# A change to a kernel

A Trainium2 kernel in raw Bass. Each change is traced through the code before it is run; then its result is given, and at the end why.

## The inputs

From the reference program:

~~~python
kernel_name = 'mk_xattn_seq_d2_seqx_r2_98df86'
~~~

The reference program's inputs, by name, type and shape:

~~~text
x: float32 [16, 256, 512]
ctx_1024: float32 [16, 256, 512]
mask_BxSxS2_bk0: bool [16, 256, 256]
L0_xattn_qn_w: float32 [512]
L0_xattn_qn_b: float32 [512]
L0_xattn_cn_w: float32 [512]
L0_xattn_cn_b: float32 [512]
L0_xattn_n2_w: float32 [512]
L0_xattn_n2_b: float32 [512]
L0_xattn_q_w: float32 [512, 512]
L0_xattn_kv_w: float32 [512, 1024]
L0_xattn_proj_w: float32 [512, 512]
L0_xattn_proj_b: float32 [512]
L0_xattn_fc1_w: float32 [512, 2048]
L0_xattn_fc1_b: float32 [2048]
L0_xattn_fc2_w: float32 [2048, 512]
L0_xattn_fc2_b: float32 [512]
L1_xattn_Wq1: float32 [16, 512, 32]
L1_xattn_Wk1: float32 [16, 512, 32]
L1_xattn_Wv1: float32 [16, 512, 32]
L1_xattn_Wq2: float32 [16, 512, 32]
L1_xattn_Wk2: float32 [16, 512, 32]
L1_xattn_Wv2: float32 [16, 512, 32]
L1_xattn_ln1_g: float32 [512]
L1_xattn_ln1_b: float32 [512]
L1_xattn_ln2_g: float32 [512]
L1_xattn_ln2_b: float32 [512]
L1_xattn_ln3_g: float32 [512]
L1_xattn_ln3_b: float32 [512]
L1_xattn_fc1_w: float32 [512, 512]
L1_xattn_fc1_b: float32 [512]
L1_xattn_fc2_w: float32 [512, 512]
L1_xattn_fc2_b: float32 [512]
~~~

## The kernel

This version passes the check below. Parts that the changes do not touch are left out, as marked.

~~~python
import math
from contextlib import ExitStack
import numpy as np
import concourse.bass as bass
from concourse import mybir
F32 = mybir.dt.float32
F32R = mybir.dt.float32r
BF16 = mybir.dt.bfloat16
I32 = mybir.dt.int32
U8 = mybir.dt.uint8
ALU = mybir.AluOpType
ACT = mybir.ActivationFunctionType
AX_X = mybir.AxisListType.X
P = 128
B, S, C = 16, 256, 512
H = 16
DH = C // H
KC = C // P
HC = P // DH
TT = S // P
# ... lines 21 to 26 left out
UNITS = KC * TT * 2
# ... lines 28 to 59 left out
class Signals(dict):
# ... lines 61 to 66 left out
    def clear(self):
        self.nc.clear_and_free_semaphores(list(self.values()))
BASE = 16512
KB = 1024
SLOT = 16 * KB
# ... lines 72 to 76 left out
        self.nc, self.kind, self.at, self.end = nc, kind, start, start + size
# ... lines 78 to 87 left out
        self.half = r("half", [P, 4])
# ... lines 89 to 98 left out
OPENING, OPENED, ROOM = "opening", "opened", "room"
# ... lines 100 to 107 left out
def product(pe, out, lhs, rhs, half=None):
    last = None
    for k in range(KC) if half is None else range(KC // 2 * half, KC // 2 * (half + 1)):
        for n, (a, c) in enumerate(PASSES):
            last = pe.matmul(out, lhs(k, a), rhs(k, c), start=(k == 0 and n == 0),
                             stop=(k == KC - 1 and n == len(PASSES) - 1))
    return last
def attention_phase(nc, kind, x_src, ctx_src, mask_src, dst, mats, vecs, common, last):
    masked_ctx, causal, cross = kind == "mask", kind == "causal", kind == "cross"
    lengths = not masked_ctx
# ... lines 118 to 136 left out
    SLOTS = {"mask": (0, 1, 2, 3), "causal": (2, 0, 4), "cross": (5, 6, 7, 0, 2)}[kind]
    W = [room(SLOT * i, SLOT)(f"w{m}", [P, 2, KC, C], F32R) for m, i in enumerate(SLOTS)]
    if masked_ctx:
# ... lines 140 to 142 left out
        cT = [rest(f"cT_{part}", [P, KC, S], F32R) for part in ("hi", "lo")]
# ... lines 144 to 149 left out
        prob = r("prob", [P, 4, TT, S])
        V = r("v", [P, TT, H, DH])
        z32 = r("z32", [P, KC, S])
        probT = room(5 * SLOT, SLOT)("probT", [P, 8, 512])
# ... lines 154 to 174 left out
    else:
        xT = [rest(f"xT_{part}", [P, KC, S], F32R) for part in ("hi", "lo")]
        probT = rest("probT", [P, 8, 512])
        prob = rest("prob", [P, 4, TT, S])
# ... lines 179 to 183 left out
        V = r("v", [P, TT, H, DH])
# ... lines 185 to 207 left out
    if causal:
        cT = xT
# ... lines 210 to 214 left out
    if cross:
# ... lines 216 to 222 left out
        cT = [r(f"cT_{part}", [P, KC, S], F32R) for part in ("hi", "lo")]
# ... lines 224 to 238 left out
        x2T = [r(f"x2T_{part}", [P, KC, S], F32R) for part in ("hi", "lo")]
        hT = [r(f"hT_{part}", [P, KC, S], F32R) for part in ("hi", "lo")]
    where = dict(zip(
        {"mask": ("SC0", "SC1", "SC2", "SC3", "PT", "O", "W0", "W1"),
         "causal": ("SC0", "SC1", "W1", "O", "SC2", "SC3", "W0", "PT"),
         "cross": ("SC0", "SC1", "W0", "O", "SC2", "SC3", "W1", "PT")}[kind],
# ... lines 245 to 248 left out
    SC = [where[f"SC{i}"] for i in range(HC)]
    PT, O, W0, W1 = where["PT"], where["O"], where["W0"], where["W1"]
    HALF = C // 2
    T_BANK = (W1, O) if causal else (SC[2], SC[3], SC[2], SC[3])
    def t_bank(b, k):
        if cross and isinstance(b, int) and b == 0:
# ... lines 255 to 262 left out
    def project_bank(b, t):
        return SC[2 + t] if isinstance(b, int) and b == B else W1
# ... lines 265 to 271 stand in the diff
    def where_vecs():
        if masked_ctx:
# ... lines 274 to 280 left out
    WIDTH = (P, S) if causal else (S, S)
    FROM = (0, P) if causal else (0, S)
    def sync(sp):
        def load_rows(b, first=False):
            if not first:
                if masked_ctx and (not isinstance(b, int) or b > 1):
# ... lines 287 to 299 left out
        def rows_by_quads(b):
            if not isinstance(b, int) or b > 2:
                hold(sp, s["t_ps"], NP * (b - 1) + 2, s)
            for t in range(TT):
                at = x_src[bass.ds(b, 1), t * P:(t + 1) * P]
                for q in range(QUADS):
                    sp.dma_start(x_quads[t][q * QUAD:(q + 1) * QUAD],
                                 at[:, :, q * P:(q + 1) * P].rearrange("o (a j) c -> j (o a) c", j=QUAD)
                                 ).then_inc(s["x_quads_loaded"], IT)
        def rows_to_see(b):
            hold(sp, s["x_seen"], b, s)
            if isinstance(b, int) and b <= 2:
# ... lines 312 to 375 left out
        if cross:
# ... lines 377 to 388 left out
            sp.wait_ge(last["v_ps"], 2 * B)
# ... lines 390 to 397 left out
        def turn(b, prev=True, nxt=True, after=True, late=True):
# ... lines 399 to 434 left out
        yield from turn(0, prev=False, late=False)
        yield from turn(1, late=False)
# ... lines 437 to 443 left out
        yield from turn(B, nxt=False, after=False)
# ... lines 445 to 450 left out
    def gpsimd(pool):
        def constants():
# ... lines 453 to 457 left out
            pool.affine_select(out=by_head, in_=by_head, compare_op=ALU.is_ge, fill=0.0, base=0,
                               pattern=[[-DH, HC], [0, DH]], channel_multiplier=1).then_inc(s["head_chain"], 1)
            pool.wait_ge(s["head_chain"], 2)
            pool.affine_select(out=by_head, in_=by_head, compare_op=ALU.is_ge, fill=0.0, base=DH - 1,
                               pattern=[[DH, HC], [0, DH]], channel_multiplier=-1).then_inc(s["head_chain"], 1)
# ... lines 463 to 465 left out
        if masked_ctx:
            pool.memset(ident[:], 0.0).then_inc(s["pool_chain"], 1)
            pool.memset(common.half[:], -0.5).then_inc(s["pool_chain"], 1)
# ... lines 469 to 479 left out
        def normalise(b):
            pool.wait_ge(s["var_ready"], b + 1)
            pool.tensor_tensor(rstd[:], rstd[:], common.half[:], ALU.pow).then_inc(s["rstd_ready"], 1)
# ... lines 483 to 488 left out
        def gain(b, k):
            hold(pool, s["t_ps"], NP * b + k + 1, s)
            at = 2 * (k // 2)
# ... lines 492 to 507 left out
        def matrix_hi(i):
            pool.wait_ge(s[f"stage_loaded{i}"], IT)
            for k in range(KC):
                pool.tensor_copy(W[i][:, 0, k], raw[i][:, k]).then_inc(s["w_hi_done"], 1)
# ... lines 512 to 527 left out
        def power(b, i):
            n = n_norms * (b - 1) + i + 1
            pool.wait_ge(s["lnvar"], n)
            pool.tensor_tensor(rstd[i][:], rstd[i][:], common.half[:, 0:TT], ALU.pow).then_inc(s["lnrstd"], 1)
# ... lines 532 to 561 left out
        def turn(b, prev=True, cur=True, nxt=True):
# ... lines 563 to 601 left out
            if not cur:
                pool.wait_ge(s["end_var"], 1)
                pool.tensor_tensor(rstd[0][:], rstd[0][:], common.half[:, 0:TT], ALU.pow).then_inc(s["end_rstd"], 1)
# ... lines 605 to 630 left out
        if masked_ctx:
            half = common.half[:, 0:TT]
            pool.wait_ge(s["first_var"], 1)
            pool.tensor_tensor(rstd[:, 0:TT], rstd[:, 0:TT], half, ALU.pow).then_inc(s["first_rstd"], 1)
# ... lines 635 to 637 left out
            pool.tensor_tensor(rstd[:, TT:], rstd[:, TT:], half, ALU.pow).then_inc(s["rstd_ready"], 1)
# ... lines 639 to 665 left out
        yield from turn(0, prev=False)
# ... lines 667 to 670 left out
        if lengths:
# ... lines 672 to 674 left out
        yield from turn(B, cur=False, nxt=False)
# ... lines 676 to 678 left out
    def scalar(act):
        def matrix_hi(i, quarters=range(KC)):
            act.wait_ge(s[f"stage_loaded{i}"], IT)
            for k in quarters:
                act.activation(W[i][:, 0, k], raw[i][:, k], ACT.Copy, scale=-SCALE if i == 0 else 1.0
                               ).then_inc(s["w_hi_done"], 1)
        def turned(b, k):
            act.wait_ge(s["t_ps"], NP * b + k + 1)
            if masked_ctx:
                at = 2 * (k // 2)
                for i in range(2):
                    ch = 2 * (k % 2) + i
                    ins = act.activation(t32[k // 2][:, k % 2, i, :], turned_rows(b, k)[:, i], ACT.Identity,
                                         scale=wcol[:, at, ch:ch + 1], bias=wcol[:, at + 1, ch:ch + 1])
                ins.then_inc(s["t_act"], 1)
                return
            if causal and k == 1 and (not isinstance(b, int) or b > 0):
                act.wait_ge(s["v_ps"], 2 * b)
            to = (xT if k < 2 else cT)[0][:, 2 * (k % 2):2 * (k % 2) + 2, :]
            act.activation(to, turned_rows(b, k), ACT.Copy).then_inc(s["t_hi"], 1)
        def qk(b, c):
            n = KC * b + c + 1
            act.wait_ge(s["qk_ps"], n)
            if c >= 2 or not isinstance(b, int) or b > 0:
                act.wait_ge(s["s_ready"], n - 2)
            elif cross:
                act.wait_ge(last["s_ready"], KC * B + c - 1)
# ... lines 706 to 717 stand in the diff
            c, h = u // HC, u % HC
            for qt in range(TT):
                w = WIDTH[qt]
                ins = act.activation(prob[:, u % 4, qt, 0:w], SC[h][:, FROM[qt]:FROM[qt] + w], ACT.Exp,
                                     bias=low[:, u % 4, qt:qt + 1], scale=-1.0,
                                     accum_out=sums[:, c // 2, qt, HC * (c % 2) + h:HC * (c % 2) + h + 1])
            ins.then_inc(s["exp_done"], 1)
        def copy(b, u):
            c = u // HC
            act.wait_ge(s["pt_ready"], UNITS * b + u + 1)
# ... lines 728 to 734 stand in the diff
        def attended(b, c, n=1):
            act.wait_ge(s["av_done"], KC * b + c + n)
            act.wait_ge(s["nan_done"], KC * b + c + n)
            for i in range(n):
                at = S * ((c + i) % 2)
                act.activation(OT[(c + i) % 2][:], O[:, at:at + S], ACT.Identity,
                               bias=nan0[:, (c + i) % KC:(c + i) % KC + 1]).then_inc(s["ot_done"], 1)
        def post_hi(b, p):
# ... lines 743 to 748 left out
            else:
                act.wait_ge(s["z_done"], KC * (b - 1) + 2 * p + 3)
                if p == 0 and (not isinstance(b, int) or b > 1):
                    act.wait_ge(s["proj_ps"], TT * (b - 1))
                ins = act.activation(zT[0][:, 2 * p:2 * p + 2, :], z32[:, 2 * p:2 * p + 2, :], ACT.Copy)
# ... lines 754 to 759 left out
        def relu(b, p):
# ... lines 761 to 764 left out
                ins = act.activation(h32[:, m, :], (W0 if p else W1)[:, i * S:(i + 1) * S], ACT.Relu,
                                     bias=f1c[:, m:m + 1])
# ... lines 767 to 777 stand in the diff
                copy(b, 0)
                copy(b, 1)
# ... lines 780 to 787 left out
            if prev:
                values(b, 1)
            if not nxt:
                yield ROOM
            for u in (4, 5, 6):
                exps(b, u)
            exps(b, 7)
            qk(b, 2)
# ... lines 796 to 802 left out
            if not prev:
                values(b, 1)
            if not nxt:
                yield ROOM
            for u in (8, 9, 10):
                exps(b, u)
            pair_kept(b, 0)
            exps(b, 11)
            qk(b, 3)
# ... lines 812 to 817 left out
            for u in (12, 13, 14):
                exps(b, u)
            exps(b, 15)
            if not prev:
                matrix_hi(3)
            if nxt:
                qk(b + 1, 0)
            copy(b, 12)
            copy(b, 13)
            copy(b, 14)
            post_hi(b + 1, 0)
# ... lines 829 to 854 stand in the diff
                copy(b, 2)
                qk(b, 2)
# ... lines 857 to 859 left out
                if first:
                    yield ROOM
# ... lines 862 to 889 stand in the diff
                exps(b, 8)
# ... lines 891 to 898 stand in the diff
                copy(b, 8)
                if first:
# ... lines 901 to 905 left out
            if nxt:
                qk(b + 1, 0)
            if cur:
# ... lines 909 to 913 left out
                exps(b, 12)
                exps(b, 13)
                exps(b, 14)
                if not nxt:
                    attended(b, 2)
                exps(b, 15)
# ... lines 920 to 923 left out
            if cur and nxt:
                copy(b, 14)
                qk(b + 1, 1)
            elif cur:
# ... lines 928 to 935 left out
        def cross_turn(b, prev, cur, nxt):
            if prev:
                copy(b, -1)
            if cur and prev:
                for u in (0, 1, 2):
                    exps(b, u)
            if prev:
                attended(b, -2, 2)
            if cur:
                exps(b, 3)
                qk(b, 2)
                copy(b, 0)
                copy(b, 1)
                copy(b, 2)
                values(b, 0)
# ... lines 951 to 964 stand in the diff
                values(b, 1)
            if prev:
                post_hi(b, 0)
# ... lines 968 to 973 stand in the diff
                if nxt and not prev:
# ... lines 975 to 982 stand in the diff
            if cur:
# ... lines 984 to 993 left out
            if cur:
                if not prev:
                    copy(b, 11)
                exps(b, 12)
                exps(b, 13)
                exps(b, 14)
                if not nxt:
                    attended(b, 2)
                if nxt and not prev:
                    qk(b + 1, 0)
                exps(b, 15)
            if nxt and prev:
                qk(b + 1, 0)
# ... lines 1007 to 1011 left out
            if nxt:
                qk(b + 1, 1)
# ... lines 1014 to 1082 left out
    def vector(dve):
# ... lines 1084 to 1162 left out
        def turned(b, k):
            dst_t = (xT if k < 2 else cT)
            sl = slice(2 * (k % 2), 2 * (k % 2) + 2)
            if masked_ctx:
                dve.wait_ge(s["t_hi"], NP * b + k + 1)
                dve.tensor_tensor(dst_t[1][:, sl, :], t32[k // 2][:, k % 2], dst_t[0][:, sl, :].bitcast(F32),
                                  ALU.subtract).then_inc(s["t_lo"], 1)
                return
            dve.wait_ge(s["t_hi"], NP * b + k + 1)
            dve.tensor_tensor(dst_t[1][:, sl, :], turned_rows(b, k), dst_t[0][:, sl, :].bitcast(F32), ALU.subtract
                              ).then_inc(s["t_lo"], 1)
# ... lines 1174 to 1179 left out
        def cuts(b, c):
# ... lines 1181 to 1183 left out
            dve.tensor_scalar(cut[:, c % 2, :], PT[:, 0:S], 0.0, None, ALU.not_equal, ALU.add,
                              accum_out=lens[:, one]).then_inc(s["len_ready"], 1)
            dve.wait_ge(s["len_ready"], n)
# ... lines 1187 to 1191 left out
        def mask_floats(b):
            dve.wait_ge(s["m_loaded"], IT * (b + 1))
            if not isinstance(b, int) or b > 0:
                dve.wait_ge(s["masked"], UNITS * b)
# ... lines 1196 to 1199 left out
        def masks_and_minima(b, u):
# ... lines 1201 to 1205 left out
            if cross:
                dve.wait_ge(s["s_ready"], KC * b + c + 1)
                ins = dve.tensor_reduce(low[:, u % 4, :], SC[h][:].rearrange("p (t k) -> p t k", t=TT), AX_X,
                                        ALU.min)
            else:
                for qt in range(TT):
                    at = slice(FROM[qt], FROM[qt] + WIDTH[qt])
                    extra = tri[:, at] if causal else mask[:, qt, :]
                    ins = dve.tensor_tensor_reduce(SC[h][:, at], SC[h][:, at], extra, 1.0, F32_MAX, ALU.add,
                                                   ALU.min, low[:, u % 4, qt:qt + 1])
            ins.then_inc(s["masked"], 1)
        def over_sums(b, p):
            dve.wait_ge(s["exp_done"], UNITS * b + 2 * HC * (p + 1))
            chain.done(dve.reciprocal(rs[:], sums[:, p]))
            chain.wait()
            dve.tensor_copy(rs32[:], rs[:].unsqueeze(3).to_broadcast([P, TT, 2 * HC, DH])).then_inc(s["rs_done"], 1)
        def normed(b, p):
            dve.wait_ge(s["z_ps"], 2 * b + p + 1)
            at = 2 * (p % 2)
            dve.tensor_tensor(z32[:, at:at + 2, :], OT[:].rearrange("p (c s) -> p c s", c=2),
                              O[:].rearrange("p (c s) -> p c s", c=2), ALU.mult).then_inc(s["z_done"], 2)
        def attended(b, c, n=1):
            dve.wait_ge(s["z_ps"], KC * b + c + n)
            c = c % KC
            some, at = slice(HC * (c % 2), HC * (c % 2 + n)), S * (c % 2)
            own = rs[:, :, some]
            chain.done(dve.reciprocal(own, sums[:, c // 2, :, some]))
            chain.wait()
            chain.done(dve.tensor_tensor(own, own, m_cur[:].unsqueeze(2).to_broadcast([P, TT, HC * n]), ALU.mult))
            chain.wait()
            dve.tensor_tensor(z[:, :, c * P:(c + n) * P].rearrange("p t (h d) -> p t h d", h=HC * n),
                              O[:, at:at + n * S].rearrange("p (t h d) -> p t h d", t=TT, h=HC * n),
                              own.unsqueeze(3).to_broadcast([P, TT, HC * n, DH]), ALU.mult).then_inc(s["z_done"], n)
# ... lines 1239 to 1245 left out
        def normed_rows(b, res=res):
            dve.wait_ge(s["lnrstd"], 2 * (b - 1) + 1)
            for t in range(TT):
# ... lines 1249 to 1254 stand in the diff
            chain.done(dve.tensor_scalar(shift[:], raw[3][:, 0], gb_col[:, 1, 0:1], None, ALU.mult))
            for k in range(1, KC):
# ... lines 1257 to 1324 left out
        def mask_turn(b, prev, cur, nxt, after=True):
# ... lines 1326 to 1392 left out
            elif nxt:
# ... lines 1394 to 1396 left out
        def causal_turn(b, prev, cur, nxt):
# ... lines 1398 to 1409 left out
            elif not cur:
# ... lines 1411 to 1413 left out
            elif prev:
# ... lines 1415 to 1433 left out
                yield ROOM
                yield ROOM
# ... lines 1436 to 1441 stand in the diff
                turned(b + 1, 1)
            else:
# ... lines 1444 to 1480 left out
        def cross_turn(b, prev, cur, nxt, after):
# ... lines 1482 to 1498 left out
            if prev:
                row_stats()
# ... lines 1501 to 1512 stand in the diff
                turned(b + 1, 0)
            if prev:
# ... lines 1515 to 1574 left out
        def last_sums():
            dve.wait_ge(s["exp_done"], UNITS * B)
            own = rs[:, :, HC:]
# ... lines 1578 to 1648 left out
        def turn(b, prev=True, cur=True, nxt=True, after=True):
# ... lines 1650 to 1659 left out
        if masked_ctx:
            front(0)
            dve.wait_ge(s["columns_ps"], 1)
            dve.tensor_copy(wcol[:].rearrange("p v k -> p k v"),
                            PT[:, 0:4 * KC].rearrange("p (k v) -> p k v", k=KC)).then_inc(s["columns_ready"], 1)
# ... lines 1665 to 1734 left out
        yield from turn(0, prev=False)
# ... lines 1736 to 1745 left out
        yield from turn(B, cur=False, nxt=False)
        if cross:
            dve.sem_inc(common.s["past_cross"], 1)
    def tensor(pe):
        def turn_over(b, k):
            src = x_in if k < 2 else c_in
            if k % 2 == 0:
                if masked_ctx and k == 0 and isinstance(b, int) and b == 0:
                    pe.wait_ge(s["first_ready"], TT)
                elif masked_ctx:
                    pe.wait_ge(s["x_ready"], 4 * b + k + 2)
                elif k == 0:
# ... lines 1758 to 1760 left out
            for i in range(2):
                ch = 2 * (k % 2) + i
                for t in range(TT):
                    tile = (src[:, t].rearrange("p (f k) -> p k f", k=KC)[:, ch] if spread(0)
# ... lines 1765 to 1776 stand in the diff
                           lambda k, p: xT[p][:, k, :], half)
        def keys(b, c, half=None):
            ins = product(pe, QK_BANK[:, S:2 * S], lambda k, a: W[1][:, a, k, c * P:(c + 1) * P],
                          lambda k, p: cT[p][:, k, :], half)
            if half != 0:
                ins.then_inc(s["qk_ps"], 1)
        def energies0(b, c):
            n = KC * b + c + 1
            pe.wait_ge(s["e0_in"], n)
            if c > 0:
                turned_free(b, c - 1)
            elif not isinstance(b, int) or b > 0:
                turned_free(b - 1, KC - 1)
            if c == 1 and isinstance(b, int) and b == 0:
                pe.wait_ge(s["len_ready"], 1)
            for n, (a, p) in enumerate(PASSES):
                ins = pe.matmul(PT[:, 0:S], Q0[:, a, :], QK[:, c % 2, 2 + p, :], start=(n == 0), stop=(n == 2))
            ins.then_inc(s["e0_ps"], 1)
        def scores(b, c):
            n = KC * b + c + 1
            r = c % 2
            pe.wait_ge(s["qk_lo"], n)
            if lengths:
# ... lines 1800 to 1806 stand in the diff
                    for h in range(HC):
                        own = slice(h * DH, (h + 1) * DH)
                        ins = pe.matmul(SC[h][:, at], QK[own, r, 1 - a, qt * P:(qt + 1) * P],
                                        QK[own, r, 2 + p, 0:WIDTH[qt]], start=(m == 0),
                                        stop=(masked_ctx and m == 2))
                if lengths:
                    for h in range(HC):
                        own = slice(h * DH, (h + 1) * DH)
                        ins = pe.matmul(SC[h][:, at], ones[own, :], cut[own, r, 0:WIDTH[qt]],
                                        start=False, stop=True)
            ins.then_inc(s["s_ready"], 1)
        def turn_probs(b, u):
# ... lines 1819 to 1834 stand in the diff
        def attend(b, c, n=1):
# ... lines 1836 to 1843 stand in the diff
                    for h in range(HC):
                        ins = pe.matmul(O[h * DH:(h + 1) * DH, at + q0:at + S], V[:, kt, HC * (c % KC) + h, :],
                                        probT[:, (HC * c + h) % 8, kt * S:kt * S + S - q0],
                                        start=(kt == 0), stop=(kt == 1))
                ins.then_inc(s["av_done"], 1)
        def attended(b, c, n=1):
            pe.wait_ge(s["ot_done"], KC * b + c + n)
            for i in range(n):
                for qt in range(TT):
                    at = S * (c % 2) + (n * qt + i) * P
                    ins = pe.transpose(O[:, at:at + P], OT[(c + i) % 2][:, qt * P:(qt + 1) * P], ident[:])
            ins.then_inc(s["z_ps"], n)
        def turn_sums(b, p):
            pe.wait_ge(s["rs_done"], 2 * b + p + 1)
            pe.wait_ge(s["ot_done"], 2 * b + p + 1)
            for i in range(2):
                for qt in range(TT):
                    ins = pe.transpose(O[:, i * S + qt * P:i * S + (qt + 1) * P],
                                       rs32[:, qt, HC * i:HC * (i + 1)].rearrange("p h d -> p (h d)"), ident[:])
# ... lines 1863 to 1871 left out
        def project(b, t, half):
            ins = product(pe, project_bank(b, t)[:], lambda k, a: zT[a][:, k, t * P:(t + 1) * P],
                          lambda k, p: W[3][:, p, k, :], half)
            if half:
                ins.then_inc(s["proj_ps"], 1)
        def feed1(b, p, halves=(0, 1)):
            for i in halves:
                m = 2 * p + i
                if p == 0 and i == 0:
                    for half in range(2):
                        pe.wait_ge(s["post_lo"], 2 * (b - 1) + half + 1)
                        product(pe, W1[:, 0:S], lambda k, a: W[3][:, a, k, 0:P], lambda k, q: x2T[q][:, k, :], half)
                    continue
                ins = product(pe, (W0 if p else W1)[:, i * S:(i + 1) * S],
# ... lines 1886 to 1888 left out
        def feed2(b, t):
            product(pe, W0[:], lambda k, a: hT[a][:, k, t * P:(t + 1) * P],
                    lambda k, p: W[4][:, p, k, :]).then_inc(s["proj_ps"], 1)
        def cross_end(b):
# ... lines 1893 to 1899 left out
            for half in range(2):
                pe.wait_ge(s["post_hi"], 2 * (b - 1) + half + 1)
# ... lines 1902 to 1912 left out
            for t in range(TT):
                for k in range(KC):
                    if t == 0:
                        pe.wait_ge(s["f1_lo"], 2 * (b - 1) + k + 1)
                    for n, (a, p) in enumerate(PASSES):
                        ins = pe.matmul(SC[t][:], hT[a][:, k, t * P:(t + 1) * P], W[4][:, p, k, :],
# ... lines 1919 to 1935 left out
        def scores_taken(b, u):
            pe.wait_ge(s["exp_done"], UNITS * b + u + 1)
# ... lines 1938 to 1947 left out
        def mask_turn(b, prev, cur, nxt):
            if prev:
# ... lines 1950 to 1953 left out
                keys(b, 1)
            turn_probs(b, 0)
# ... lines 1956 to 1967 stand in the diff
            queries(b, 2)
            keys(b, 2)
            turn_probs(b, 4)
            turn_probs(b, 5)
            if prev:
# ... lines 1973 to 1979 stand in the diff
                yield ROOM
            if prev:
                project(b, 0, 1)
            else:
                values(b, 1, 1)
# ... lines 1985 to 1990 left out
            queries(b, 3).then_inc(s["x_left"], 1)
            keys(b, 3)
# ... lines 1993 to 1999 stand in the diff
                yield ROOM
            if prev:
# ... lines 2002 to 2008 left out
            if nxt and prev:
# ... lines 2010 to 2013 left out
                keys(b + 1, 0)
            elif nxt:
# ... lines 2016 to 2020 left out
            if nxt and not prev:
                pe.wait_ge(s["t_lo"], NP * (b + 2))
                keys(b + 1, 0)
            if nxt:
                if prev:
                    pe.wait_ge(s["proj_read"], TT * b + 1)
# ... lines 2027 to 2033 stand in the diff
            else:
                yield ROOM
            turn_probs(b, 15)
        def causal_turn(b, prev, cur, nxt):
# ... lines 2038 to 2055 left out
            keys(b, 2, 0)
            turn_probs(b, 1)
# ... lines 2058 to 2064 stand in the diff
            turn_probs(b, 3)
            scores(b, 1)
            if not nxt:
# ... lines 2068 to 2086 stand in the diff
            if not nxt:
                yield ROOM
# ... lines 2089 to 2101 left out
            turn_probs(b, 8)
            if nxt:
# ... lines 2104 to 2110 stand in the diff
            else:
                yield ROOM
# ... lines 2113 to 2117 left out
                pe.wait_ge(s["qk_lo"], KC * (b + 1) + 1)
                queries(b + 1, 1)
# ... lines 2120 to 2138 stand in the diff
                values(b + 1, 0, 1)
        def cross_turn(b, prev, cur, nxt):
            if prev:
# ... lines 2142 to 2146 left out
                keys(b, 2)
                turn_probs(b, 0)
            if cur and prev:
                energies0(b, 1)
                pe.wait_ge(s["proj_read"], TT * (b - 1) + 1)
                values(b, 0, 0)
                turn_probs(b, 1)
# ... lines 2154 to 2160 stand in the diff
            if cur:
                scores(b, 1)
                pe.wait_ge(s["qk_lo"], KC * b + 3)
                queries(b, 3)
                keys(b, 3)
# ... lines 2166 to 2169 left out
            if nxt and not prev:
                scores_taken(b, 6)
# ... lines 2172 to 2182 stand in the diff
                pe.wait_ge(s["t_lo"], NP * (b + 1) + 2)
                scores(b, 2)
                pe.wait_ge(s["v_ready"], 2 * b + 2)
                turn_over(b + 1, 2)
# ... lines 2187 to 2194 stand in the diff
                    pe.wait_ge(s["qk_lo"], KC * (b + 1))
                else:
# ... lines 2197 to 2200 left out
            if cur:
                energies0(b, 3)
                if prev:
                    values(b, 1, 1)
# ... lines 2205 to 2211 left out
            if prev:
                feed1(b, 0, (1,))
# ... lines 2214 to 2220 stand in the diff
                feed1(b, 1, (0,))
                attended(b, 0, 2)
# ... lines 2223 to 2232 left out
            if nxt:
# ... lines 2234 to 2241 left out
                keys(b + 1, 0)
# ... lines 2243 to 2255 left out
                queries(b + 1, 1)
                energies0(b + 1, 0)
# ... lines 2258 to 2267 stand in the diff
                turn_probs(b, 14)
            if nxt and prev:
                keys(b + 1, 1)
            elif nxt:
                keys(b + 1, 1, 1)
        def turn(b, prev, cur, nxt):
            if cross and not cur:
                cross_end(b)
            elif cross:
                cross_turn(b, prev, cur, nxt)
            elif masked_ctx and not cur:
# ... lines 2279 to 2281 left out
        def first_queries():
            first_product(QK_BANK[:, 0:S], 0, lambda k, a: W[0][:, a, k, 0:P], lambda k, p: xT[p][:, k, :], 0)
        def first_keys():
            first_product(QK_BANK[:, S:2 * S], 1, lambda k, a: W[1][:, a, k, 0:P], lambda k, p: cT[p][:, k, :],
                          NP - 2).then_inc(s["qk_ps"], 1)
        def first_values():
            pe.wait_ge(s["w_lo_done"], 3 * KC)
            values(0, 0, 0)
            values(0, 0, 1)
        if masked_ctx:
            pe.wait_ge(s["pool_setup"], 1)
            pe.wait_ge(s["vec_loaded"], IT * NV)
            for k in range(KC):
                for q in range(QUADS):
                    ins = pe.matmul(PT[q * QUAD:(q + 1) * QUAD, 4 * k:4 * k + 4],
# ... lines 2297 to 2308 left out
            values(0, 0, 0)
# ... lines 2310 to 2325 left out
        if cross:
            pe.wait_ge(last["v_ready"], 2 * B)
# ... lines 2328 to 2349 left out
            pe.wait_ge(last["copied"], UNITS * (B - 1) + 12)
# ... lines 2351 to 2354 left out
            pe.wait_ge(s["len_ready"], 1)
            yield OPENING
            pe.wait_ge(last["exp_done"], UNITS * B)
            pe.wait_ge(last["copied"], UNITS * B - 2)
# ... lines 2359 to 2365 left out
            pe.wait_ge(last["copied"], UNITS * B)
# ... lines 2367 to 2385 left out
def mlp_phase(nc, x_src, dst, normed, w1, w2, n_w, n_b, b1, b2, common, last):
# ... lines 2387 to 2410 left out
    for n, bank in enumerate(banks(nc, "mlp", ("acc2", "acc3", "turned0", "turned1", "acc0", "acc1", "f1_0", "f1_1"))):
# ... lines 2412 to 2421 left out
    W = [Room(nc, "mlp", SLOT * i, SLOT)(f"w{n}", [P, 2, 4, 512], F32R) for n, i in enumerate((2, 1, 0, 3, 4, 5, 6, 7))]
    def part_of(w, i):
        return W[i][:, w]
    def sync(sp):
# ... lines 2426 to 2429 left out
        def normed_rows(b):
            hold(sp, s["xn_ready"], NT * (b + 1), s)
            sp.dma_start(n_t[bass.ds(b, 1)].rearrange("o p t c -> p (o t) c"), xn[:]).then_inc(s["xn_kept"], IT)
            hold(sp, s["t_ps"], KC * b, s)
            hold(sp, s["xn_kept"], IT * b, s)
            for q in range(QUADS):
                sp.dma_start(by_quad[q * QUAD:(q + 1) * QUAD],
                             n_q[bass.ds(b, 1), :, q * P:(q + 1) * P].rearrange("o (a j) f -> j (o a) f", j=QUAD)
                             ).then_inc(s["quads_loaded"], IT)
# ... lines 2439 to 2473 left out
    def gpsimd(pool):
        def power(b):
            pool.wait_ge(s["var_ready"], b + 1)
            pool.tensor_tensor(rstd[:], rstd[:], common.half[:], ALU.pow).then_inc(s["rstd_ready"], 1)
# ... lines 2478 to 2497 left out
    def scalar(act):
        def matrix_hi(i, quarters=range(4)):
            act.wait_ge(s[f"stage_loaded{i % 2}"], IT * (i // 2 + 1))
            for k in quarters:
                act.activation(part_of(0, i)[:, k, :], stage[:, i % 2, k, :], ACT.Copy).then_inc(s["w_hi"], 1)
        def turned(b, k):
            act.wait_ge(s["t_ps"], KC * b + k + 1)
            if k >= 2:
                act.wait_ge(s["t_lo"], KC * b + k - 1)
            act.activation(xT32[:, k % 2, :], TB[k % 2][:], ACT.Identity, scale=ncol[:, 0, k:k + 1],
                           bias=ncol[:, 1, k:k + 1]).then_inc(s["t_act"], 1)
# ... lines 2509 to 2561 left out
    def vector(dve):
# ... lines 2563 to 2590 left out
        def turned(b, k):
            dve.wait_ge(s["t_act"], KC * b + k + 1)
            dve.tensor_copy(xT[0][:, k, :], xT32[:, k % 2, :]).then_inc(s["t_hi"], 1)
            dve.wait_ge(s["t_hi"], KC * b + k + 1)
            dve.tensor_tensor(xT[1][:, k, :], xT32[:, k % 2, :], xT[0][:, k, :].bitcast(F32), ALU.subtract
                              ).then_inc(s["t_lo"], 1)
# ... lines 2597 to 2624 left out
        dve.wait_ge(last["v_ps"], 2 * B)
# ... lines 2626 to 2675 left out
    def tensor(pe):
# ... lines 2677 to 2695 left out
        def down(b, m, first=False):
# ... lines 2697 to 2699 left out
            for t in range(NT):
                if first and m == 0:
                    if t == 0:
                        pe.wait_ge(last["copied"], HC * KC * B)
# ... lines 2704 to 2742 left out
        yield from turn(0, first=True)
# ... lines 2744 to 2758 left out
    normed = nc.dram_tensor("normed_rows", [B, S, C], F32).ap()
# ... lines 2760 to 2821 left out
~~~

## The check

Each version is built for the chip and then run in the instruction-level simulator with its race detector on. The run must end, and the outputs must be finite and agree with the reference within bounds. A version can fail by a data race, a semaphore race, a deadlock, NaN or inf, wrong values, a read of memory that it has not written, or a refusal by the build. The simulator fills memory that was never written with NaN and refuses most reads of bytes that still belong to an earlier tile.

## Change 1, to the kernel above

~~~diff
--- before.py
+++ after.py
@@ -265,7 +265,11 @@
     QK_BANK = W1 if cross else W0
     V_BANK = W0 if cross else W1
     POST_BANK = (W1, O) if cross else (SC[2], O)
-    PT_BANK = (SC[0], SC[1], PT, PT)
+    def shared(b):
+        return isinstance(b, int) and (b == B - 1 or cross and b == 0)
+    def probs_bank(b, u):
+        h = u % HC
+        return PT if h == 3 or h == 2 and shared(b) else SC[h]
     END_BANK = (W0, PT, SC[2], SC[3])
     s = Signals(nc, kind)
     stored = common.s[f"{kind}_stored"]
@@ -706,12 +710,11 @@
             G = QK_BANK
             act.activation(QK[:, c % 2, 1:3, :], G[:].rearrange("p (a s) -> p a s", a=2), ACT.Copy
                            ).then_inc(s["qk_hi"], 1)
-        def values(b, h):
-            act.wait_ge(s["v_ps"], 2 * b + h + 1)
-            if not isinstance(b, int) or b > 0:
-                act.wait_ge(s["av_done"], KC * b - (0 if h else 2))
-            act.activation(V[:, :, h * H // 2:(h + 1) * H // 2, :],
-                           V_BANK[:].rearrange("p (t h d) -> p t h d", t=TT, d=DH), ACT.Copy
+        def values(b, t):
+            act.wait_ge(s["v_ps"], 2 * b + t + 1)
+            if t == 0 and (not isinstance(b, int) or b > 0):
+                act.wait_ge(s["av_done"], KC * b)
+            act.activation(V[:, t], V_BANK[:].rearrange("p (h d) -> p h d", d=DH), ACT.Copy
                            ).then_inc(s["v_ready"], 1)
         def exps(b, u):
             act.wait_ge(s["masked"], UNITS * b + u + 1)
@@ -728,7 +731,7 @@
             if u % HC == 0 and (c >= 2 or not isinstance(b, int) or b > 0):
                 act.wait_ge(s["av_done"], KC * b + c - 1)
             n = sum(WIDTH)
-            act.activation(probT[:, u % 8, 0:n], PT_BANK[u % HC][:, 0:n], ACT.Copy).then_inc(s["copied"], 1)
+            act.activation(probT[:, u % 8, 0:n], probs_bank(b, u)[:, 0:n], ACT.Copy).then_inc(s["copied"], 1)
         def pair_kept(b, p):
             act.wait_ge(s["av_done"], KC * b + 2 * p + 2)
             act.activation(OT[:], O[:], ACT.Copy).then_inc(s["ot_done"], 1)
@@ -767,11 +770,13 @@
             ins.then_inc(s["f1_act"], 1)
         def mask_turn(b, prev, cur, nxt):
             if cur and prev:
-                for u in (0, 1, 2):
-                    exps(b, u)
+                values(b, 0)
+                exps(b, 0)
+                exps(b, 1)
             if prev:
                 pair_kept(b, -1)
             if cur and prev:
+                exps(b, 2)
                 exps(b, 3)
                 qk(b, 1)
             if cur:
@@ -829,26 +834,26 @@
             if not nxt:
                 yield ROOM
             copy(b, 15)
-            if nxt:
-                values(b + 1, 0)
-            else:
+            if not nxt:
                 yield ROOM
         def causal_turn(b, prev, cur, nxt):
             first = not prev
             if prev:
                 copy(b, -1)
+            if not cur:
+                yield ROOM
+            if cur:
+                exps(b, 0)
             if cur and prev:
                 values(b, 0)
-            if not cur:
-                yield ROOM
-            if cur:
-                for u in (0, 1, 2):
-                    exps(b, u)
+            if cur:
+                exps(b, 1)
             if cur and prev:
                 attended(b, -2, 2)
             elif prev:
                 attended(b, -1)
             if cur:
+                exps(b, 2)
                 exps(b, 3)
                 copy(b, 0)
                 copy(b, 1)
@@ -862,28 +867,30 @@
                     yield ROOM
                 for u in (4, 5, 6):
                     exps(b, u)
+                if nxt:
+                    copy(b, 4)
                 exps(b, 7)
                 if not nxt:
                     values(b, 1)
-                copy(b, 4)
+                    copy(b, 4)
                 copy(b, 5)
                 if first:
                     yield ROOM
                     yield ROOM
-                qk(b, 3)
                 if not nxt:
+                    qk(b, 3)
                     yield ROOM
                 copy(b, 6)
-            if nxt:
-                turned(b + 1, 0)
-            elif cur:
-                yield ROOM
-            if cur:
+                if nxt:
+                    qk(b, 3)
+                else:
+                    yield ROOM
                 if first:
                     yield ROOM
                     yield ROOM
                 copy(b, 7)
                 if nxt:
+                    turned(b + 1, 0)
                     turned(b + 1, 1)
                 else:
                     yield ROOM
@@ -891,8 +898,6 @@
                 if not nxt:
                     yield ROOM
                 exps(b, 9)
-                if nxt:
-                    values(b, 1)
                 exps(b, 10)
                 attended(b, 0, 2)
                 exps(b, 11)
@@ -951,14 +956,24 @@
                 copy(b, 3)
                 for u in (4, 5, 6):
                     exps(b, u)
-                exps(b, 7)
-                qk(b, 3)
-                copy(b, 4)
-                copy(b, 5)
+                if not prev:
+                    exps(b, 7)
+                    qk(b, 3)
+                    copy(b, 4)
+                    copy(b, 5)
+                else:
+                    copy(b, 4)
+                    exps(b, 7)
+                    copy(b, 5)
+                    copy(b, 6)
+                    qk(b, 3)
             if nxt:
                 turned(b + 1, 0)
+            if cur and prev:
+                copy(b, 7)
+            if nxt:
                 turned(b + 1, 1)
-            if cur:
+            if cur and not prev:
                 copy(b, 6)
                 copy(b, 7)
             if not prev:
@@ -968,6 +983,8 @@
                 post_hi(b, 1)
             if cur:
                 exps(b, 8)
+                if prev:
+                    values(b, 1)
                 if nxt and not prev:
                     turned(b + 1, 2)
                 exps(b, 9)
@@ -975,8 +992,6 @@
                     turned(b + 1, 3)
                 exps(b, 10)
                 exps(b, 11)
-                if prev:
-                    values(b, 1)
                 copy(b, 8)
             if prev:
                 relu(b, 0)
@@ -1249,6 +1264,9 @@
                 ins = dve.tensor_scalar(res[:, t], res[:, t], minus_mean[0][:, t:t + 1], rstd[0][:, t:t + 1],
                                         ALU.add, ALU.mult)
             ins.then_inc(s["res_done"], 1)
+        def values(b, t):
+            dve.wait_ge(s["v_ps"], 2 * b + t + 1)
+            dve.tensor_copy(V[:, t], V_BANK[:].rearrange("p (h d) -> p h d", d=DH)).then_inc(s["v_ready"], 1)
         def shift_parts():
             dve.wait_ge(s["vec_loaded"], IT * NV)
             dve.wait_ge(s["stage_loaded3"], IT)
@@ -1436,6 +1454,8 @@
             cuts(b, 2)
             if prev and nxt:
                 add_z(b)
+            if nxt:
+                values(b, 1)
             qk_lo(b, 3)
             if nxt:
                 turned(b + 1, 0)
@@ -1501,12 +1521,13 @@
                 ln_var(b, 0)
             if cur:
                 cuts(b, 2)
+            if prev:
+                normed_rows(b)
+            if cur:
                 qk_lo(b, 3)
             if nxt and not prev:
                 turned(b + 1, 0)
                 turned(b + 1, 1)
-            if prev:
-                normed_rows(b)
             if cur:
                 minima(b, 2, (0, 1))
             if nxt and prev:
@@ -1765,12 +1786,10 @@
                             else src[:, t, ch * P:(ch + 1) * P])
                     ins = pe.transpose(t_bank(b, k)[:, i * S + t * P:i * S + (t + 1) * P], tile, ident[:])
             ins.then_inc(s["t_ps"], 1)
-        def values(b, h, half, part=None):
-            t = half
-            ins = product(pe, V_BANK[:, t * HALF:(t + 1) * HALF],
-                          lambda k, a: cT[a][:, k, t * P:(t + 1) * P],
-                          lambda k, c: W[2][:, c, k, h * HALF:(h + 1) * HALF], part)
-            if half and part != 0:
+        def values(b, t, part=None):
+            ins = product(pe, V_BANK[:], lambda k, a: cT[a][:, k, t * P:(t + 1) * P],
+                          lambda k, c: W[2][:, c, k, :], part)
+            if part != 0:
                 ins.then_inc(s["v_ps"], 1)
         def queries(b, c, half=None):
             return product(pe, QK_BANK[:, 0:S], lambda k, a: W[0][:, a, k, c * P:(c + 1) * P],
@@ -1800,7 +1819,7 @@
                 pe.wait_ge(s["cut_ready"], n)
             if c > 0 or not isinstance(b, int) or b > 0:
                 pe.wait_ge(s["exp_done"], UNITS * b + HC * c)
-                pe.wait_ge(s["copied"], UNITS * b + HC * c - 2)
+                pe.wait_ge(s["copied"], UNITS * b + HC * c - 1)
             for qt in range(TT):
                 at = slice(FROM[qt], FROM[qt] + WIDTH[qt])
                 for m, (a, p) in enumerate(PASSES):
@@ -1819,16 +1838,23 @@
             n = UNITS * b + u + 1
             h = u % HC
             pe.wait_ge(s["exp_done"], n)
-            if h == 3:
+            own = isinstance(b, int) and b == B if u < 0 else shared(b)
+            if h == (2 if own else 3):
+                probs_free(b, u // HC)
+            if h == 3 and (own or cross and u < 0):
                 pe.wait_ge(s["copied"], n - 1)
             at = 0
             for kt in range(TT):
                 for qt in range(TT):
                     if kt * P < WIDTH[qt]:
-                        ins = pe.transpose(PT_BANK[h][:, at:at + P], prob[:, u % 4, qt, kt * P:(kt + 1) * P],
+                        ins = pe.transpose(probs_bank(b, u)[:, at:at + P], prob[:, u % 4, qt, kt * P:(kt + 1) * P],
                                            ident[:])
                         at += P
             ins.then_inc(s["pt_ready"], 1)
+        def probs_free(b, c):
+            turned_free(b, c)
+            if lengths and not (isinstance(b, int) and KC * b + c + 1 >= KC * B):
+                pe.wait_ge(s["len_ready"], KC * b + c + 2)
         def turned_free(b, c):
             if c > 0 or not isinstance(b, int) or b > 0:
                 pe.wait_ge(s["copied"], UNITS * b + HC * c)
@@ -1836,8 +1862,8 @@
             pe.wait_ge(s["z_done"], KC * b + c + 1)
             for c in range(c, c + n):
                 pe.wait_ge(s["copied"], UNITS * b + HC * (c + 1))
-                if c % 2 == 0:
-                    pe.wait_ge(s["v_ready"], 2 * b + 1 + c // 2)
+                if c == 0:
+                    pe.wait_ge(s["v_ready"], 2 * b + 2)
                 at = S * (c % 2)
                 for kt in range(TT):
                     q0 = P if causal and kt else 0
@@ -1956,12 +1982,9 @@
             turn_probs(b, 1)
             if prev:
                 turn_sums(b, -1)
-            turned_free(b, 0)
             turn_probs(b, 2)
             pe.wait_ge(s["v_ready"], 2 * b + 1)
-            values(b, 1, 0)
-            if prev:
-                values(b, 1, 1)
+            values(b, 1, None if prev else 0)
             turn_probs(b, 3)
             scores(b, 1)
             pe.wait_ge(s["qk_lo"], KC * b + 2)
@@ -1973,7 +1996,6 @@
                 pe.wait_ge(s["post_lo"], 2 * b)
                 pe.wait_ge(s["v_ready"], 2 * b + 2)
                 project(b, 0, 0)
-            turned_free(b, 1)
             turn_probs(b, 6)
             if not nxt:
                 scores_taken(b, 7)
@@ -1993,7 +2015,6 @@
             turn_probs(b, 8)
             turn_probs(b, 9)
             turn_sums(b, 0)
-            turned_free(b, 2)
             turn_probs(b, 10)
             if not nxt:
                 scores_taken(b, 11)
@@ -2027,7 +2048,6 @@
                 else:
                     pe.wait_ge(s["v_ready"], 2 * b + 2)
                 values(b + 1, 0, 0)
-            turned_free(b, 3)
             turn_probs(b, 14)
             if nxt:
                 values(b + 1, 0, 1)
@@ -2058,7 +2078,6 @@
             if prev:
                 attended(b, -2, 2)
             keys(b, 2, 1)
-            pe.wait_ge(s["len_ready"], KC * b + 2)
             turn_probs(b, 2)
             pe.wait_ge(s["v_ready"], 2 * b + 1)
             values(b, 1, 0)
@@ -2068,19 +2087,18 @@
                 values(b, 1, 1)
             pe.wait_ge(s["qk_lo"], KC * b + 3)
             queries(b, 3)
+            if nxt:
+                keys(b, 3, 0)
             energies0(b, 2)
             turn_probs(b, 4)
-            keys(b, 3, 0)
+            keys(b, 3, 1 if nxt else 0)
             turn_probs(b, 5)
-            keys(b, 3, 1)
-            if nxt:
-                values(b, 1, 1, 0)
-            else:
-                yield ROOM
-            pe.wait_ge(s["len_ready"], KC * b + 3)
+            if not nxt:
+                keys(b, 3, 1)
+                yield ROOM
             turn_probs(b, 6)
             if nxt:
-                values(b, 1, 1, 1)
+                values(b, 1, 1)
             else:
                 yield ROOM
             turn_probs(b, 7)
@@ -2104,7 +2122,6 @@
                 keys(b + 1, 0)
             turn_probs(b, 9)
             attended(b, 0, 2)
-            pe.wait_ge(s["len_ready"], KC * b + 4)
             turn_probs(b, 10)
             if nxt:
                 values(b + 1, 0, 0)
@@ -2120,19 +2137,16 @@
             else:
                 yield ROOM
             if nxt:
+                keys(b + 1, 1, 0)
                 energies0(b + 1, 0)
             turn_probs(b, 12)
             if nxt:
-                keys(b + 1, 1, 0)
+                keys(b + 1, 1, 1)
             else:
                 yield ROOM
             turn_probs(b, 13)
             if not nxt:
                 attended(b, 2)
-            if nxt:
-                keys(b + 1, 1, 1)
-                pe.wait_ge(s["len_ready"], KC * (b + 1) + 1)
-            else:
                 yield ROOM
             turn_probs(b, 14)
             if nxt:
@@ -2154,7 +2168,6 @@
             if prev:
                 attended(b, -2, 2)
             if cur:
-                pe.wait_ge(s["len_ready"], KC * b + 2)
                 turn_probs(b, 2)
                 values(b, 0, 1)
                 turn_probs(b, 3)
@@ -2172,11 +2185,14 @@
                 turn_over(b + 1, 0)
                 scores_taken(b, 7)
                 turn_over(b + 1, 1)
-            if cur:
+            if cur and not prev:
                 pe.wait_ge(s["v_ready"], 2 * b + 1)
                 values(b, 1, 0)
-                pe.wait_ge(s["len_ready"], KC * b + 3)
                 turn_probs(b, 6)
+            elif cur:
+                turn_probs(b, 6)
+                pe.wait_ge(s["v_ready"], 2 * b + 1)
+                values(b, 1, 0)
             if cur and not prev:
                 values(b, 1, 1)
                 turn_probs(b, 7)
@@ -2187,8 +2203,8 @@
                 pe.wait_ge(s["qk_lo"], KC * (b + 1))
                 turn_over(b + 1, 3)
             elif cur:
+                turn_probs(b, 7)
                 scores(b, 2)
-                turn_probs(b, 7)
             if prev:
                 pe.wait_ge(s["res_done"], b)
                 if cur:
@@ -2214,7 +2230,6 @@
             if cur:
                 turn_probs(b, 9)
             if cur:
-                pe.wait_ge(s["len_ready"], KC * b + 4)
                 turn_probs(b, 10)
             pe.wait_ge(s["v_ready"], 2 * b + 2)
             if prev:
@@ -2258,10 +2273,6 @@
             if prev:
                 pe.wait_ge(s["proj_read"], TT * (b - 1) + 2)
                 feed2(b, 1)
-            if nxt:
-                pe.wait_ge(s["len_ready"], KC * (b + 1) + 1)
-            elif cur:
-                turned_free(b, 3)
             if nxt and not prev:
                 keys(b + 1, 1, 0)
             if cur:
~~~

### Trace

1. Hunks in order.
 - `PT_BANK` (SC0, SC1, PT, PT) becomes `probs_bank`: unit h=2 goes to SC[2], or to PT when `shared(b)` holds (b = B-1, or cross with b = 0).
 - ACT `values(b, t)` now writes V[:, t], 512 columns. `copy` reads `probs_bank`.
 - ACT turns: mask moves `values(b+1, 0)` to the start of the next turn. Causal reorders copies, qk and turned, and drops `values(b, 1)` when nxt. Cross with prev reorders copies 4 to 7, and `values(b, 1)` follows `exps(b, 8)`.
 - DVE gets `values`, used in causal when nxt. Cross `normed_rows` moves ahead of `qk_lo(b, 3)`.
 - PE: `values(b, t, part)`; `scores` waits `copied` one higher; `turn_probs` absorbs the `turned_free` and `len_ready` waits; `attend` waits `v_ready` 2b+2 at c = 0; keys and values are reordered.

2. Shapes. `product(pe, V_BANK[:], ...)` writes 512 fp32, exactly one 2 KiB bank, with moving rows W[2][:, c, k, :] of 512. Part 0 runs k = 0, 1 with start; part 1 runs k = 2, 3 with stop. The old arguments (0, 0), (0, 1), (1, 0), (1, 1) remain meaningful: each t gets one `v_ps` increment, since `if part != 0` fires once. In mask with prev, `part=None` runs all k and increments once. Causal last turn: keys(b,3,0), then keys(b,3,1), one `qk_ps`. The counts hold.

3. New DVE operand. `dve.tensor_copy(V[:, t], V_BANK[...])` reads PSUM fp32 and writes SBUF; both are legal. Could it overwrite V still read by `attend` of b-1? It waits `v_ps` 2b+2. PE issues that product after `pe.wait_ge(s["v_ready"], 2 * b + 1)`, which comes from ACT's t = 0 copy, and that copy waited `av_done` KC*b. For b = 3 this is av_done 12, so all attends of b = 2 are done. The same chain puts the DVE increment to 2b+2 after ACT's 2b+1, so no ambiguity arises on `v_ready`. On ACT, t = 1 omits the av_done wait but follows t = 0 on the same chain.

4. Does the first causal DVE write meet an older phase's bytes? The old ACT `values(0, 0)` already wrote half the heads of both t rows, so its guard covered V[:, 1] too, and the new DVE write follows that ACT copy. Closed as far as printed.

5. Attend. V rows are now split by kt, so c = 0 needs both halves. `if c == 0: wait v_ready 2b+2` gives that; later c follow in PE order, and for c = -2, -1 the earlier c = 0 wait stands. Could the wait come before the values product? In cross with prev, `values(b, 1, 1)` follows `energies0(b, 3)`, and ACT now reads it right after exps 8. Some attend calls are left out.

6. PT and SC[2] hazards. Unit 6 of b = 3: `probs_bank` is SC[2], and exp_done 16*3+7 says ACT has finished reading SC[2]. scores(b, 2) rewrites SC[2] after `copied` 16b+7, so copies 0 to 6 are done. Unit 7 uses PT after `turned_free(b, 1)` (copied 16b+4, unit 3 gone) and len_ready 4b+3 (cut 2 has read PT). The removed `copied n-1` is not needed there, since unit 6 is elsewhere.

7. Shared batches. Unit 6 goes to PT after `probs_free`; unit 7 then waits `copied n-1`. Edge b = 1, u = -1 in cross: `own` is false, but unit 14 of b = 0 was in PT; `cross and u < 0` keeps the wait copied 15. At b = B, u = -1: own is true, copied n-1. len_ready for b = B-1, c = 3 would be 4B+1, which never arrives; the guard `KC * b + c + 1 >= KC * B` skips it.

8. Deadlock from the raised scores wait? It needs copy 4c-2 on ACT before the exps of group c. In mask and causal the old turn_probs(4c+3) already waited on that copy, and it is printed before scores(b, 1). Cross with prev had scores(b, 2) before unit 7; now ACT runs copy 4, exps 7, copy 5, copy 6, qk 3, and PE runs unit 6, values part 0, unit 7, scores 2. Copy 6 needs only unit 6. No cycle. In cross b = 0, copy 6 follows turned(1, 0) and turned(1, 1), whose t_ps come before `scores(b, 2)` on PE.

9. Causal DVE: cuts(b,2), values(b,1), qk_lo(b,3). PE gives v_ps after unit 6; unit 6 needs exps 6. qk(b,3) on ACT after copy 6 feeds qk_lo(b,3), with keys(b,3,1) issued before unit 5. Unit 7 needs cuts(b,2), which comes before. No cycle is found. `turned(b+1, 1)` still waits v_ps 2(b+1) before overwriting xT chunks 2 and 3, the ones part 1 reads; chunks 0 and 1 are read by part 0 earlier in PE order.

10. Mask `values(b+1, 0)` moved to the next turn: W1 is rewritten by `values(b, 1)` only after `v_ready` 2b+1. av_done KC*b comes from PE's attend of the previous group, which depends on copy 15, earlier on ACT. Closed.

11. Can `turn_over` write SC[2] while a probability sits in it? `T_BANK` names SC[2] outside causal. Cross b = 0 does this and is covered by `shared(0)`. For mask, the bank choice of `t_bank` and the calls' places are left out, so no fault is shown.

12. Cross `normed_rows` before `qk_lo(b, 3)`: its input `lnrstd` comes from the pool after `ln_var(b, 0)`, already issued. PE waits res_done b before qk_lo 4b+4, which matches the new order.

13. Weighing: no printed line yields a certain fault. The riskiest new access is unit 4c+2 in SC[2], closed for scores by `copied ... HC * c - 1`; its overlap with turned input banks in mask remains the open risk, as a data race. Forecast: it passes.

Verdict before the run: it passes the check (chance of passing: 60 in 100).

### Result

The version passed the check.

## Why change 1 passed

A near version failed with a data race:

~~~text
PsumBankConflict: PSUM bank conflict (core 0): PE WRITE(causal_probsT) and the earlier DVE READ(causal_probsT) both use PSUM bank 7, partitions 0-31, and nothing orders them: the earlier instruction is DVE instruction #3701 and engine PE is only synchronized with DVE instructions through #3699.
[cut]
~~~

From that version to this one:

~~~diff
--- before.py
+++ after.py
@@ -1839,7 +1839,8 @@
             h = u % HC
             pe.wait_ge(s["exp_done"], n)
-            if h == (2 if shared(b) else 3):
+            own = isinstance(b, int) and b == B if u < 0 else shared(b)
+            if h == (2 if own else 3):
                 probs_free(b, u // HC)
-            if h == 3 and (shared(b) or u < 0 and (cross or isinstance(b, int) and b == B)):
+            if h == 3 and (own or cross and u < 0):
                 pe.wait_ge(s["copied"], n - 1)
             at = 0
~~~

The fragile case is unit -1 at b = B-1: the last unit of batch B-2, transposed one turn late. `shared(B-1)` is true, but unit 14 of B-2 went to SC[2], so unit -1 is the first probability write into PT after `cuts` read it.

The near version tested `h == (2 if shared(b) else 3)`. For u = -1, h is 3, so the test failed and `probs_free` was skipped. Its `shared(b)` arm still waited `copied`, but that orders PE against ACT, not DVE. Likely the message's DVE read is `cuts(B-1, 0)`, reading `PT[:, 0:S]`; the PE write is then unit -1. The message shows the same bank 7 with nothing ordering them.

In this version `own` is false there, because `isinstance(b, int) and b == B if u < 0`. `probs_free(B-1, -1)` then waits `len_ready` KC*15 - 1 + 2 = 61, which is the count for that first cut. The former kernel had `pe.wait_ge(s["len_ready"], KC * (b + 1) + 1)`, also 61 at b = 14, before unit 14; this change removed it.

The rule is from the message and the PSUM skill page: two engines on one bank and quadrant must be ordered. Whether the near version's cross phase would also race at b = B-1 is not run.

On a chip. No chip run of this version is shown, and a pass in the simulator leaves that open.

The trace in hindsight. Step 7 came nearest. It checked `own` at b = 1 and b = B, but not at b = B-1 with u = -1, the edge the near version broke. Step 13 named the SC[2] reuse as the riskiest access instead.

Step 8 is false in "the old turn_probs(4c+3) already waited on that copy": for `scores(b, c)` the unit is 4c-1. For c = 1 it is unit 3, which waited for copy 2.

Steps 4, 5 and 11 rest partly on left-out lines. The pass settles, for the simulator, the doubt left in step 11 and repeated in step 13 about mask input turning in SC[2].

To carry over. When per-call waits move into a helper that picks a bank by batch, evaluate it for units carried over from the previous batch at each special batch. Check that the first writer into a shared PSUM bank still waits for the other engine's last reader.
